# A change to a kernel

A Trainium2 kernel in raw Bass. Each change is traced through the code before it is run; then its result is given, and at the end why.

## The inputs

From the reference program:

~~~python
kernel_name = 'mk_gnn_preln_d2_gnn_r8_f81a59'
~~~

The reference program's inputs, by name, type and shape:

~~~text
x: float32 [6250, 256]
src: int32 [100000]
dst: int32 [100000]
edge_attr_256: float32 [100000, 256]
L0_gnn_u: float32 [64, 256]
L0_gnn_Wq: float32 [256, 256]
L0_gnn_bq: float32 [256]
L0_gnn_Wk: float32 [256, 256]
L0_gnn_bk: float32 [256]
L0_gnn_Wv: float32 [256, 256]
L0_gnn_bv: float32 [256]
L0_gnn_Wo: float32 [256, 256]
L0_gnn_bo: float32 [256]
L0_gnn_W1: float32 [256, 768]
L0_gnn_b1: float32 [256]
L0_gnn_W2: float32 [256, 256]
L0_gnn_b2: float32 [256]
L1_gnn_W1: float32 [256, 256]
L1_gnn_b1: float32 [256]
L1_gnn_Wn: float32 [512, 256]
L1_gnn_bn: float32 [256]
L1_gnn_w_param: float32 [256]
L1_gnn_b_param: float32 [256]
~~~

## The kernel

This version passes the check below. Parts that the changes do not touch are left out, as marked.

~~~python
import itertools
from contextlib import ExitStack
import concourse.bass as bass
from concourse import mybir
F32, F16 = mybir.dt.float32, mybir.dt.float16
I32, I16 = mybir.dt.int32, mybir.dt.int16
ALU = mybir.AluOpType
ACT = mybir.ActivationFunctionType
AX = mybir.AxisListType.X
P = 128
N, E, D = 6250, 100000, 256
HEADS = 8
DH = D // HEADS
KD = D // P
# ... lines 15 to 18 left out
SW = 128
NWS = -(-N // SW)
GROUPS = 5
SPREAD = 1
G1 = GROUPS - SPREAD
SORTS = G1 + GROUPS
EG = E // GROUPS
KP = 125
COLS = EG // KP
# ... lines 28 to 37 left out
SLOTS, TB = 5, 4
BEATS = -(-TILES // TB)
OHS = 12
# ... lines 41 to 55 stand in the diff
TURN_ATOM = FINAL_ATOM + 5
BIAS_ATOM = FINAL_ATOM + 9
ATOMS = FINAL_ATOM + 13
# ... lines 59 to 67 left out
EBLK = EB * P
EBLKS = -(-SPREAD * EG // EBLK)
# ... lines 70 to 82 left out
FIRST = 13
WBLOCK = 6
# ... lines 85 to 89 left out
VECS = ["bq", "bk", "bv", "bo", "b1", "lb1", "wp", "bp"]
class Chain:
    def __init__(self, eng, sem, base=0):
        self.eng, self.sem, self.base, self.n = eng, sem, base, 0
# ... lines 94 to 96 left out
    def sync(self):
        self.eng.wait_ge(self.sem, self.base + self.n)
    def do(self, ins):
        self.mark(ins)
        self.sync()
def gnn_program(nc, a, out):
    ctx = ExitStack()
    with ctx:
        def sb(name, shape, dt=F32):
            return ctx.enter_context(nc.sbuf_tensor(name, shape, dt))
        def sem(name):
            return ctx.enter_context(nc.semaphore(name))
        y0_dram = nc.dram_tensor("y0_scratch", (NW, P, CH), F32).ap()
# ... lines 110 to 115 stand in the diff
        store = sb("store", [P, (NW + 2 * CHB) * CH])
        oh = sb("oh", [P, CHB * CH])
        dist = sb("dist", [P, 2 * CH])
        msk = sb("msk", [P, NWS * COLS], F16)
        cum = sb("cum", [P, NWS * COLS], F16)
        hits = sb("hits", [P, BATCH * P], F16)
        win = sb("win", [P, SORTS * COLS], F16)
        v1 = sb("v1", [P, SORTS * COLS], F16)
        v2 = sb("v2", [P, SORTS * COLS], F16)
# ... lines 125 to 139 left out
        w1bT = sb("w1bT", [P, KD * D])
        w2T = sb("w2T", [P, KD * D])
# ... lines 142 to 145 left out
        ident = sb("ident", [P, P])
        tri = sb("tri", [P, P])
        ones = sb("ones", [P, P])
        zr = sb("zr", [P, BOTH], F16)
# ... lines 150 to 162 stand in the diff
        wexp = sb("wexp", [P, KD])
        rwexp = sb("rwexp", [P, KD])
        kv = sb("kv", [P, 2, KD])
        maskh = sb("maskh", [P, KD, HEADS])
        k8 = sb("k8", [P, KD, HEADS])
        v8 = sb("v8", [P, KD, HEADS])
        qk = sb("qk", [P, KD, HEADS])
        y9 = sb("y9", [P, KD, HEADS + 1])
        m9 = sb("m9", [HEADS + 1, D])
# ... lines 172 to 180 left out
        bank = [ctx.enter_context(nc.psum_tensor(f"bank{i}", [P, 512], F32)) for i in range(8)]
        pt, pS, pR, pA, pB = bank[0:4], bank[4], bank[5], bank[6], bank[7]
# ... lines 183 to 191 left out
        after = RING * D + BATCH * TILES
# ... lines 193 to 204 left out
        w1_raw, wo_raw, w2_raw = raw([P, 2, 3 * D]), raw([P, 2, D]), raw([P, 2, D])
# ... lines 206 to 208 left out
        vrow = raw([P, P])[0:2 * len(VECS), :]
        keys = msk[:, 0:4 * GROUPS * COLS].bitcast(I32)
# ... lines 211 to 216 stand in the diff
        zeros = pre[:, 0:10 * D]
        at = [0]
# ... lines 219 to 230 left out
        fold = [t[:, 2 * CH * c:2 * CH * (c + 1)].bitcast(F32) for t in (msk, cum) for c in range(FSLOTS // 2)]
        w1aT, w1cT, woT = slot2k(oh, 0), slot2k(oh, 1), slot2k(oh, 2)
# ... lines 233 to 237 left out
        def vec(name, k):
            c = 2 * VECS.index(name) + k
# ... lines 240 to 249 stand in the diff
        s_g = [sem(f"s_rows{b}") for b in range(SLOTS)]
        s_abs, s_oh, s_mm, s_acc = (sem(n) for n in ("s_abs", "s_oh", "s_mm", "s_acc"))
# ... lines 252 to 277 left out
        s_fl = [sem(f"s_y0load{i}") for i in range(CBODIES)]
        s_fs = sem("s_resultstore")
# ... lines 280 to 295 stand in the diff
        WORK = list(itertools.accumulate((job_weight(a) for a in range(ATOMS)), initial=0.0))
        def spread_over(budgets):
# ... lines 298 to 302 left out
        BLOCKS = spread_over([1.0] * (WBLOCK + 1) + [2.0] * (FIRST - WBLOCK - 1) + [0.76] * (EBLKS - 2 - FIRST)) + [range(0)] * 2
# ... lines 304 to 351 left out
        K = slice(0, KP)
        @block.sync
        def _(sp):
            whole = (EBLKS - 1) * EBLK
            sp.dma_start(raw_src[0:EBLKS - 1, :], a["src"][0:whole].rearrange("(r f) -> r f", r=EBLKS - 1)).then_inc(s_src, 16)
            sp.dma_start(raw_src[EBLKS - 1:EBLKS, 0:ELAST * EB], a["src"][whole:SPREAD * EG].unsqueeze(0)).then_inc(s_src, 16)
# ... lines 358 to 364 left out
            for n, key in enumerate(("src", "dst")):
                sp.dma_start(keys[0:KP, n * GROUPS * COLS:(n + 1) * GROUPS * COLS].rearrange("p (g f) -> p g f", g=GROUPS),
                             a[key].rearrange("(g p f) -> p g f", g=GROUPS, p=KP)).then_inc(s_keys, 16)
            for b in range(1, ESLOTS):
                edge_load(b)
            for n, name in enumerate(VECS):
                sp.dma_start(vrow[2 * n:2 * n + 2, :], a[name].rearrange("(k p) -> k p", k=2)).then_inc(s_vec, 16)
# ... lines 372 to 387 left out
            def x_norm(n):
                if n < CHB:
                    sp.wait_ge(s_bn0, NW)
# ... lines 391 to 400 stand in the diff
                if b + ESLOTS < EBLKS:
                    edge_load(b + ESLOTS)
# ... lines 403 to 405 left out
                elif chunk_of(b) is not None and chunk_of(b) + CHB < NW:
# ... lines 407 to 411 left out
            sp.wait_ge(s_z, 1)
            for r in range(COPIES):
# ... lines 414 to 419 stand in the diff
            def x_chunk(n):
                q = n % CHB
# ... lines 422 to 436 left out
            for n in range(NW + 3):
                if n < NW:
                    y0_store(n)
                if 1 <= n <= NW:
# ... lines 441 to 446 stand in the diff
                if n < LASTS:
                    sp.wait_ge(s_fy, n + 1)
# ... lines 449 to 466 left out
        def _(gp):
            gp.memset(zeros, 0.0).then_inc(s_zt, 1)
            gp.iota(rows0[0:KP, :], pattern=[[0, G1], [1, COLS]], base=0, channel_multiplier=COLS).then_inc(s_gi, 1)
            gp.iota(dec_a[:, :], pattern=[[1, 2 * P]], base=0, channel_multiplier=0).then_inc(s_gi, 1)
            gp.iota(dec_b[:, 0:2], pattern=[[P, 2]], base=0, channel_multiplier=1).then_inc(s_gi, 1)
            gp.memset(ones[:, :], 1.0).then_inc(s_gi, 1)
            gp.memset(zr[:, :], 0.0).then_inc(s_gi, 1)
            gp.wait_ge(s_gi, 5)
            gp.affine_select(out=tri[:, :], in_=ones[:, :], compare_op=ALU.is_gt, fill=0.0, base=0,
# ... lines 476 to 481 stand in the diff
                    gp.wait_ge(s_ix, b + 1)
                if j % 2 == 0:
                    gp.wait_ge(s_mg, t // 2 + 1)
                if nth_on_copy(t) == 0:
                    gp.wait_ge(s_zf[r], 16)
                else:
                    gp.wait_ge(s_sa[r], 16 * nth_on_copy(t))
                gp.indirect_dma_start(out=aggc_dram[r][:, :], out_offset=bass.IndirectOffsetOnAxis(ap=idx1[:, b, j:j + 1], axis=0),
                                      in_=merged[:, t // 2 % MSLOTS, (t % 2) * D:(t % 2 + 1) * D], in_offset=None,
                                      compute_op=ALU.add).then_inc(s_sa[r], 16)
            for r in range(COPIES):
                gp.wait_ge(s_sa[r], 16 * sum(copy_of(t) == r for t in range(ETILES)))
            gp.sem_inc(s_z, 1)
            gp.wait_ge(s_a1, 2 + NW)
            gp.wait_ge(s_ps, 16 * NW)
            def fold_piece(to, by, n):
                into, off = (aggc_dram[r].rearrange("(p c) f -> p (c f)", p=P)[:, n * PIECE:(n + 1) * PIECE] for r in (to, by))
                gp.dma_start(into, off, accum_op=ALU.add).then_inc(s_fa, 16)
            def gathers(table_dram, g):
                gp.wait_ge(s_dec, g + 1)
                stage = 0 if g < G1 else 1
                for t in range(TILES):
# ... lines 504 to 510 left out
                    if done:
                        gp.wait_ge(s_mm, done)
# ... lines 513 to 516 left out
                    if t % 8 == 7 and g < 2 and n < PIECES:
                        if g and n == 0:
                            gp.wait_ge(s_fa, 16 * PIECES)
# ... lines 520 to 522 left out
            def clear(n):
                gp.wait_ge(s_ys[n % CHB], 16 * (n // CHB) + 16)
                gp.memset(agg[:, n * CH:(n + 1) * CH], 0.0).then_inc(s_z2, 1)
            for n in range(NW):
                gp.wait_ge(s_h2, n + 1)
                at = agg[:, n * CH:(n + 1) * CH]
                gp.tensor_tensor(at, at, slot2k(ring, n % CHB), ALU.add).then_inc(s_y0, 1)
# ... lines 530 to 533 left out
            for q in range(CHB):
                gp.wait_ge(s_gs[q], 16 * CBODIES)
            gp.wait_ge(s_hs, 16 * NW)
            for g in range(G1, SORTS):
                gathers(g_dram[:, :], g)
            for n in range(LASTS):
                if n % CHB == 0:
                    gp.wait_ge(s_fl[n // CHB], 16 * CHB)
                    gp.wait_ge(s_nr, n // CHB + 1)
# ... lines 543 to 546 left out
                gp.wait_ge(s_o, n + 1)
                at = pre[:, n * CH:(n + 1) * CH]
                gp.tensor_tensor(at, at, agg[:, n * CH:(n + 1) * CH], ALU.add).then_inc(s_fy, 1)
        @block.scalar
        def _(act):
            act.wait_ge(s_zt, 1)
            for r in range(2):
                act.dma_start(aggc_dram[r].rearrange("(p c e) f -> p c (e f)", p=P, c=5),
                              zeros.unsqueeze(1).to_broadcast([P, 5, 10 * D])).then_inc(s_zf[r], 16)
# ... lines 556 to 558 left out
            act.dma_start(w1_raw, a["w1"].rearrange("(k p) f -> p k f", p=P)).then_inc(s_w, 16)
            act.dma_start(wo_raw, a["wo"].rearrange("(k p) f -> p k f", p=P)).then_inc(s_w, 16)
            act.dma_start(w2_raw, a["w2"].rearrange("(k p) f -> p k f", p=P)).then_inc(s_w, 16)
            act.dma_start(wq_raw, a["wq"].rearrange("(k p) f -> p k f", p=P)).then_inc(s_w, 16)
            for r in range(2, COPIES):
# ... lines 564 to 573 stand in the diff
                xq = slot2k(ring, n % CHB)
                for j in range(2):
                    k = n * 2 + j
# ... lines 577 to 579 left out
            def h_out(n):
                act.wait_ge(s_tp, n + CHB + 1)
                act.copy(slot2k(ring, CHB + n % 2), pt[0][:, :]).then_inc(s_hT, 1)
            def weights_out(n):
                act.wait_ge(s_wtr, n + 1)
                act.copy(w9[0:HEADS, n % 2, :], pt[0][0:HEADS, 0:WIN]).then_inc(s_w9, 1)
# ... lines 586 to 600 left out
            for b in range(EBLKS):
                n, last = chunk_of(b), after_chunk(b)
                if b == WBLOCK:
                    weights_ready()
                if b == FIRST - 1:
# ... lines 606 to 612 stand in the diff
                    act.activation(soft[:, 1, last % 2, :], soft[:, 0, last % 2, :], ACT.Exp).then_inc(s_e, 1)
                if n is not None:
                    h_out(n)
# ... lines 616 to 657 left out
            act.wait_ge(s_rank, G1 + 1)
# ... lines 659 to 732 left out
        def _(dve):
            def ts(o, i, a1, a2, o0, o1=None):
                return dve.tensor_scalar(o, i, a1, a2, o0, o1) if o1 is not None else dve.tensor_scalar(o, i, a1, a2, o0)
# ... lines 736 to 742 left out
            dve.wait_ge(s_gi, CONSTS)
# ... lines 744 to 755 left out
            dve.sem_inc(s_rows, 1)
            dve.wait_ge(s_srct, 1)
            pc.do(dve.tensor_copy(scol[:, :, :], pS[:, 0:ETILES].rearrange("p (j b) -> p j b", j=EB)))
            pc.mark(ts(dcol[:, :, :], scol[:, :, :], trash[:, :], None, ALU.subtract))
            pc.do(ts(key16[:, :, :], scol[:, :, :], float(KEY0), None, ALU.add))
            pc.do(dve.tensor_copy(skey[:, :, :], key16.bitcast(F16)[:, :, :]))
            dve.sem_inc(s_scol, 1)
            dve.wait_ge(s_keys, 32)
            pc.do(ts(part_a[K, :], sort_keys[K, :], 7, None, ALU.logical_shift_right))
            pc.do(dve.tensor_copy(win[K, :], part_a[K, :]))
            pc.do(ts(v2i[K, :], sort_keys[K, :], float(KEY0), None, ALU.add))
            half = G1 * COLS
# ... lines 768 to 776 stand in the diff
                        pc.mark(dve.tensor_tensor(dot[:, k, :], w[:, k, :], u_bc, ALU.mult))
                    pc.sync()
                    pc.do(dve.tensor_reduce(kv[:, n, :], dot, AX, ALU.add))
                    c = 2 * VECS.index(bias)
                    pc.do(dve.tensor_tensor(kv[:, n, :], kv[:, n, :], vcol[:, c:c + 2], ALU.add))
# ... lines 782 to 802 stand in the diff
                me, mo, qe, qo = (st[:, :, c] for c in (1, 4, 2, 5))
                pc.mark(dve.tensor_tensor(mean[:, :], me, mo, ALU.add))
                pc.mark(dve.tensor_tensor(var[:, :], me, mo, ALU.subtract))
                pc.mark(dve.tensor_tensor(nmr[:, :], qe, qo, ALU.add))
                pc.sync()
                pc.mark(dve.tensor_tensor(var[:, :], var[:, :], var[:, :], ALU.mult))
                pc.mark(ts(mean[:, :], mean[:, :], 0.5, None, ALU.mult))
                pc.mark(ts(nmr[:, :], nmr[:, :], 1.0 / D, EPS, ALU.mult, ALU.add))
                pc.sync()
                pc.do(dve.scalar_tensor_tensor(out=var[:, :], in0=var[:, :], scalar=0.25, in1=nmr[:, :],
                                               op0=ALU.mult, op1=ALU.add))
                dve.sem_inc(s_var, 1)
                dve.wait_ge(s_sq, which)
                pc.do(dve.reciprocal(rstd[:, :], rstd[:, :]))
                pc.do(dve.scalar_tensor_tensor(out=nmr[:, :], in0=mean[:, :], scalar=-1.0, in1=rstd[:, :],
# ... lines 818 to 853 stand in the diff
                    do(dve.tensor_tensor(cmpw[:, :, 0:NWS], iotac[:, :].unsqueeze(2).to_broadcast([P, 2, NWS]),
                                         firstj[:, :].unsqueeze(1).to_broadcast([P, 2, NWS]), ALU.is_ge))
                elif n == PLACE_ATOM + 7:
# ... lines 857 to 867 stand in the diff
                elif n == SPLIT_ATOM:
                    do(ts(dec_c[K, :], place[K, :], 7, None, ALU.logical_shift_right))
                    do(ts(place[K, :], place[K, :], P - 1, None, ALU.bitwise_and))
                elif n == SPLIT_ATOM + 1:
                    do(dve.tensor_copy(rtab[K, :], place[K, :]))
                    do(dve.tensor_copy(ttab[K, :], dec_c[K, :]))
                elif n == SPLIT_ATOM + 2:
                    pass
                elif n == SPLIT_ATOM + 3:
                    dve.sem_inc(s_rank, 1)
            first = Chain(dve, s_sort)
            def column_atom(sig, n):
# ... lines 880 to 893 left out
                elif op == 1:
                    if at:
                        dve.wait_ge(s_col, at)
                    dve.tensor_tensor(grid(hits[K, :], P), numbers(P), pairs(rtab, 0)(P), ALU.is_equal).then_inc(s_hit, 1)
# ... lines 898 to 903 left out
            def final_atom(sig, n):
                w128 = pR[:, 128:128 + JT]
                if n == 0:
                    dve.wait_ge(s_offr, sig + 1)
                    dve.scalar_tensor_tensor(out=jobtile, in0=w128, scalar=-1.0 / SW, in1=dec_a[:, 0:JT],
                                             op0=ALU.mult, op1=ALU.add).then_inc(s_lag, 1)
                    ts(off_all[:, sig % 2 * JW:sig % 2 * JW + JT], pR[0:1, 128:128 + JT], float(D // SW), None, ALU.mult)
                elif n == 1:
# ... lines 912 to 915 left out
                    ts(lagr[:, :], jobtile[0:1, :], float(sig * TILES), None, ALU.add).then_inc(s_lag, 1)
                elif n == 2:
                    dve.wait_ge(s_lag, 4 * sig + 2)
                    ts(lagr[:, :], lagr[:, :], RING - 1, None, ALU.bitwise_and).then_inc(s_lag, 1)
                elif n == 3:
                    dve.wait_ge(s_scat, sig + 1)
                    dve.tensor_copy(code[:, :], pS[:, 0:TILES]).then_inc(s_code, 1)
                    dve.tensor_copy(node16, pS[:, NLOC:NLOC + TILES]).then_inc(s_code, 1)
                    dve.wait_ge(s_lag, 4 * sig + 3)
                    ts(slot_all[:, sig % 2 * JW:sig % 2 * JW + JT], lagr[:, :], 8, None, ALU.logical_shift_left).then_inc(s_lag, 1)
                elif n == 4:
                    dve.wait_ge(s_code, 2 * sig + 1)
                    base = (SPREAD + sig) * EG if sig < G1 else 0
                    ts(idx_all[:, sig % 2 * TILES:(sig % 2 + 1) * TILES], codei[:, :], float(base - KEY0), float(base),
                       ALU.add, ALU.max).then_inc(s_dec, 1)
                    dve.wait_ge(s_code, 2 * sig + 2)
                    ts(nodes, node16i, float(KEY0), None, ALU.subtract).then_inc(s_node, 1)
                elif n == BIAS_ATOM - FINAL_ATOM - 1:
                    dve.wait_ge(s_turn, sig + 1)
                    dve.tensor_copy(turned[:, 0, :], pS[:, TURN:TURN + P])
                    dve.tensor_copy(turned[0:TREST, 1, :], pR[0:TREST, TURN:TURN + P]).then_inc(s_node, 1)
                elif n == ATOMS - FINAL_ATOM - 1:
# ... lines 938 to 940 left out
                    dve.sem_inc(s_off, 1)
# ... lines 942 to 949 left out
            def add_job(g, p):
# ... lines 951 to 964 left out
                dve.tensor_tensor(to, pt[n % TB][:, 0:D], to, ALU.add).wait_op(s_mm, n + 1, "sem-ge").then_inc(s_acc, 1)
# ... lines 966 to 987 left out
            def first_rows(b):
                dve.wait_ge(s_same, b + 1)
                dve.scalar_tensor_tensor(out=firsts[:, :, b], in0=seen[:, :, b], scalar=1.5, in1=dcol[:, :, b],
                                         op0=ALU.is_lt, op1=ALU.mult).then_inc(s_first, 1)
            def targets(b):
                dve.wait_ge(s_first, b + 1)
                ts(idx1[:, b, :], firsts[:, :, b], trash[:, :], None, ALU.add).then_inc(s_ix, 1)
# ... lines 995 to 999 left out
            def scores(n):
                dve.wait_ge(s_sc, n + 1)
                sc, d = soft[:, 2, n % 2, :].rearrange("p (j h) -> p j h", j=2), soft[:, 0, n % 2, :]
                dve.scalar_tensor_tensor(out=sc, in0=pt[0][:, 0:2 * HEADS].rearrange("p (j h) -> p j h", j=2),
                                         scalar=float(DH) ** -0.5, in1=sbias[:, :, :], op0=ALU.mult, op1=ALU.add).then_inc(s_scv, 1)
                dve.wait_ge(s_scv, n + 2)
                dve.tensor_tensor(d, soft[:, 2, n % 2, :], soft[:, 2, n % 2, :], ALU.subtract).then_inc(s_d, 1)
            def weights(n):
# ... lines 1008 to 1010 left out
                dve.tensor_tensor(soft[:, 1, n % 2, :], soft[:, 1, n % 2, :], soft[:, 2, n % 2, :], ALU.mult).then_inc(s_wg, 1)
# ... lines 1012 to 1040 left out
            def fold_in(n):
                dve.wait_ge(s_fc[n % FSLOTS], loads_before(n % FSLOTS) + 16 * (n // FSLOTS + 1))
                at = agg[:, n * CH:(n + 1) * CH]
                dve.tensor_tensor(at, fold[n % FSLOTS], at, ALU.add).then_inc(s_fi, 1)
            def add_sums(n):
# ... lines 1046 to 1048 left out
                dve.tensor_tensor(pc_, pt[n % 2][:, :], pc_, ALU.add).then_inc(s_t1, 1)
# ... lines 1050 to 1053 left out
            for n in range(NW):
# ... lines 1055 to 1062 left out
                dve.tensor_tensor(x2, x2, b2bc[:, :].unsqueeze(1).to_broadcast([P, 2, D]), ALU.add).then_inc(s_xb, 1)
                dve.wait_ge(s_xb, n + 1)
                dve.wait_ge(s_p2, n + 1)
                dve.tensor_tensor(agg[:, n * CH:(n + 1) * CH], pt[2 + n % 2][:, :], xq, ALU.add).then_inc(s_x1, 1)
# ... lines 1067 to 1072 left out
            def h2_out(n):
                dve.wait_ge(s_t2, n + 1)
                dve.tensor_copy(slot2k(oh, n % CHB), pt[n % 2][:, :]).then_inc(s_h2T, 1)
# ... lines 1076 to 1098 left out
            def ratio(n):
# ... lines 1100 to 1102 left out
                ts(slot2k(ring, q), sums_at[q][:, :], 1e-6, 0.9999999, ALU.max, ALU.min).then_inc(s_v4, 1)
            def unsigmoid(n):
                q = n % CHB
                dve.wait_ge(s_lnd, n + 1)
                dve.tensor_tensor(slot2k(ring, q), slot2k(ring, q), slot2k(oh, q), ALU.subtract).then_inc(s_dif, 1)
# ... lines 1108 to 1112 left out
            def bundle(n):
                dve.wait_ge(s_bm, n + CHB + 1)
                bc = bnbc[:, :].unsqueeze(1).to_broadcast([P, 2, D])
                dve.tensor_tensor(agg[:, n * CH:(n + 1) * CH].rearrange("p (j f) -> p j f", j=2),
                                  pt[n % CHB % 2][:, :].rearrange("p (j f) -> p j f", j=2), bc, ALU.add).then_inc(s_bd, 1)
            def scale(n):
# ... lines 1119 to 1123 left out
                ts(rtop[:, at], tops[:, at], 1e-30, None, ALU.max).then_inc(s_top, 1)
                dve.wait_ge(s_top, 2 * n + 2)
                dve.reciprocal(rtop[:, at], rtop[:, at]).then_inc(s_tr, 1)
            def norm_in(i):
                dve.wait_ge(s_sqd, CHB * (i + 1))
                at = slice(i * 2 * CHB, (i + 1) * 2 * CHB)
                ts(var[:, at], ss[:, at], 2.0 ** -100, None, ALU.max).then_inc(s_nv, 1)
            def norm_out(i):
# ... lines 1132 to 1138 left out
                dve.tensor_tensor(rstd[:, at], var[:, at], nmr[:, at], ALU.mult).then_inc(s_nr, 1)
# ... lines 1140 to 1157 left out
            for n in range(LASTS, NW):
                dve.wait_ge(s_o2, n - LASTS + 1)
                at = pre[:, n * CH:(n + 1) * CH]
                dve.tensor_tensor(at, at, agg[:, n * CH:(n + 1) * CH], ALU.add).then_inc(s_fy2, 1)
        @block.tensor
        def _(pe):
            for s, n in ((s_tp, CHB), (s_scv, 1), (s_a1, 2),
                         (s_pv, 2), (s_bm, CHB), (s_bd, 2)):
                pe.sem_inc(s, n)
            def mm(o, l, r, start, stop, skip=False):
                return pe.matmul(o, l, r, start=start, stop=stop, skip_group_check=skip)
            pe.wait_ge(s_gi, CONSTS)
            pe.wait_ge(s_rows, 1)
            for j in range(EB):
                r = pe.transpose(pS[:, j * EBLKS:(j + 1) * EBLKS],
# ... lines 1173 to 1212 stand in the diff
            def job_windows(alone):
                for j in range(2):
                    width = min(P, JT - j * P)
                    r = mm(pR[:, 128 + j * P:128 + j * P + width], w2c[:, j:j + 1].to_broadcast([P, P]), ident[:, 0:width],
                           alone, alone or j == 1, not alone)
                return r
            def turn_nodes(sig):
                pe.wait_ge(s_node, 2 * sig + 1)
                pe.transpose(pS[:, TURN:TURN + P], nodes[:, 0:P], ident[:, :])
                pe.transpose(pR[0:TREST, TURN:TURN + P], nodes[:, P:TILES], ident[:, :]).then_inc(s_turn, 1)
            def job_biases(sig):
                pe.wait_ge(s_pick, sig + 1)
                pe.wait_ge(s_node, 2 * sig + 2)
                mm(pR[:, 128:128 + JT], turned[:, 0, :], pick[:, 0, :], True, False, True)
# ... lines 1227 to 1232 stand in the diff
            def close_slots():
                mm(pS[:, 0:BOTH], zr[:, 0:P], zr[:, :], False, True, True).then_inc(s_scat, 1)
            def columns(sig, batch):
# ... lines 1236 to 1240 left out
                for a in range(BATCH // 2):
                    for i in range(2):
                        mm(pS[:, 0:TILES], column(ohr[K, b, 0, :], a, i), column(tmov[K, b, :], a, i), False, False, True)
# ... lines 1244 to 1252 stand in the diff
                if n >= 0 and n % COLUMN_OPS == COLUMN_OPS - 1 and n // COLUMN_OPS < BATCHES:
                    columns(sig, n // COLUMN_OPS)
# ... lines 1255 to 1258 left out
                elif a == BIAS_ATOM:
# ... lines 1260 to 1319 left out
            for b in range(EBLKS):
                n = chunk_of(b)
                atoms = BLOCKS[b]
                half = len(atoms) // 2
                if b == WBLOCK:
# ... lines 1325 to 1331 stand in the diff
                    weight_transpose(n - 1)
                elif n is None and chunk_of(b - CSTEP) == NW - 1:
                    weight_transpose(NW - 1)
                for k in atoms[:half]:
                    sort_atom(0, k)
                if b + 1 < EBLKS:
# ... lines 1338 to 1458 left out
            def bundle_product(n):
# ... lines 1460 to 1463 left out
                for j in range(2):
                    for k in range(2 * KD):
                        src = slot2k(ring, CHB + q) if k < KD else slot2k(ring, q)
# ... lines 1467 to 1493 left out
~~~

## The check

Each version is built for the chip and then run in the instruction-level simulator with its race detector on. The run must end, and the outputs must be finite and agree with the reference within bounds. A version can fail by a data race, a semaphore race, a deadlock, NaN or inf, wrong values, a read of memory that it has not written, or a refusal by the build. The simulator fills memory that was never written with NaN and refuses most reads of bytes that still belong to an earlier tile. The race detector takes semaphore waits and drains, with what follows from them, as order. Queue order serves between TensorE's matmuls and transposes, except in the row-tile case below; on another engine it does not order a compute instruction's write after an earlier compute instruction's read, whatever the distance. It also counts as data races, when nothing orders them, two engines on one PSUM bank and 32-partition quadrant, reads included; two matmuls from different row tiles of one tiling mode into one bank and quadrant; and two Pool instructions in which different Q7 cores both read or both write the same 16 partitions, the cores being counted from each operand's start partition. A wait on an engine's compute instruction covers its earlier compute instructions. Most reads of SBUF or PSUM bytes last written under another tensor's name are refused, padding included.

## Change 1, to the kernel above

~~~diff
--- before.py
+++ after.py
@@ -41,15 +41,16 @@
 QUAD = 4
 SEGS = 7
 WSEG = NWS // SEGS
-SLOTW = 2
 BATCH = 4
 BATCHES = COLS // BATCH
 COLUMN_OPS = 4
-SCAN_ATOM = SEGS
-COUNT_ATOM = SCAN_ATOM + -(-NWS // SLOTW)
-PLACE_ATOM = COUNT_ATOM + 2
-SLOT_ATOM = PLACE_ATOM + 9
-TREE_ATOM = SLOT_ATOM + -(-NWS // SLOTW)
+COUNT_ATOM = SEGS
+CC_ATOM = COUNT_ATOM + 3
+PLACE_ATOM = CC_ATOM + 5
+PRE_ATOM = PLACE_ATOM + 13
+PW = 3
+PRES = -(-NWS // PW)
+TREE_ATOM = PRE_ATOM + PRES
 SPLIT_ATOM = TREE_ATOM + 8
 RANK_ATOMS = SPLIT_ATOM + 4
 FINAL_ATOM = RANK_ATOMS + BATCHES * COLUMN_OPS + 5
@@ -110,6 +111,7 @@
         aggc_dram = [nc.dram_tensor(f"agg_copy{r}", (AROWS, D), F32).ap() for r in range(COPIES)]
         pre_dram = nc.dram_tensor("pre_scratch", (NW, P, CH), F32).ap()
         ht_dram = nc.dram_tensor("ht_scratch", (NW, P, CH), F32).ap()
+        brow_dram = nc.dram_tensor("column_starts", (2, NWS * COLS), F16).ap()
         g_dram = nc.dram_tensor("g_table", (NBLK * P, D), F32).ap()
         g_chunks = g_dram.rearrange("(c j p) f -> c p j f", p=P, j=2)
         agg = sb("agg", [P, NW * CH])
@@ -150,13 +152,14 @@
         iota1 = sb("iota1", [P, SW])
         iota2 = sb("iota2", [P, JT, 2], F16)
         iotac = sb("iotac", [P, 2])
-        cnt = sb("cnt", [P, NWS])
+        tri16 = sb("tri16", [P, P], F16)
+        pick16 = sb("pick16", [P, 2 * NWS - 1], F16)
+        startc = sb("startc", [P, 1])
         toti = sb("toti", [P, NWS], I32)
         totf = sb("totf", [P, NWS])
         endr = sb("endr", [P, NWS])
         startr = sb("startr", [P, NWS])
         firstj = sb("firstj", [P, NWS])
-        adj = sb("adj", [P, NWS])
         cmpw = sb("cmpw", [P, 2, NWS + 1])
         w2c = sb("w2c", [P, 2])
         vcol = sb("vcol", [P, 2 * len(VECS)])
@@ -211,6 +214,10 @@
         sort_keys = keys[:, SPREAD * COLS:2 * GROUPS * COLS]
         rows0 = msk[:, 4 * GROUPS * COLS:4 * GROUPS * COLS + 2 * G1 * COLS].bitcast(I32)
         part_a = cum[:, 0:2 * SORTS * COLS].bitcast(I32)
+        cumf = cum[:, :].bitcast(F32)
+        colcnt, colend, colstart = (cumf[0:NWS, n * COLS:(n + 1) * COLS] for n in range(3))
+        diag = cumf[0:NWS, 3 * COLS:3 * COLS + NWS]
+        brow = cum[0:NWS, 8 * COLS:10 * COLS]
         v2i = v2[:, :].bitcast(I16)
         v1i = v1[:, :].bitcast(I16)
         codei = code[:, :].bitcast(I16)
@@ -240,10 +247,14 @@
             return vcol[:, c:c + 1]
         s_keys, s_w, s_w3, s_vec = (sem(n) for n in ("s_keys", "s_w", "s_w3", "s_vec"))
         s_gi, s_p = sem("s_gpconst"), sem("s_vprologue")
-        s_vt, s_vc, s_wt, s_wtc, s_we = sem("s_vt"), sem("s_vc"), sem("s_wt"), sem("s_wtc"), sem("s_we")
-        s_k8, s_qk, s_qkc, s_y, s_yc, s_m, s_mc = (sem(n) for n in
-                                                    ("s_k8", "s_qk", "s_qkc", "s_y", "s_yc", "s_m", "s_mc"))
+        s_wt, s_wtc, s_we = sem("s_wt"), sem("s_wtc"), sem("s_we")
+        s_attv, s_attp = sem("s_attention_vector"), sem("s_attention_tensor")
+        VC, K8, QKC, YC, MC = range(1, 6)
+        VT, QK, Y, M = range(1, 5)
         s_sort, s_cnt, s_pre, s_w2, s_offr = (sem(n) for n in ("s_sort", "s_cnt", "s_pre", "s_w2", "s_offr"))
+        s_mask, s_cc, s_start, s_startd, s_startl = (sem(n) for n in
+                                                     ("s_mask", "s_colcount", "s_colstart", "s_startstore", "s_startload"))
+        s_pf, s_pfd = sem("s_prefix"), sem("s_placed")
         s_col, s_colmm, s_scat, s_dec = (sem(n) for n in ("s_col", "s_colmm", "s_scat", "s_dec"))
         s_hit, s_code, s_lag = sem("s_hit"), sem("s_code"), sem("s_lag")
         s_node, s_pick, s_turn, s_nl = (sem(n) for n in ("s_node", "s_pick", "s_turn", "s_jobbias"))
@@ -280,16 +291,14 @@
         s_o, s_fy, s_bn0, s_v4 = (sem(n) for n in ("s_o", "s_fy", "s_bn0", "s_v4"))
         s_o2, s_fy2 = sem("s_relu2"), sem("s_result2")
         s_top, s_tr = sem("s_top"), sem("s_rowscale")
-        CONSTS = 7
+        CONSTS = 10
         def job_weight(a):
-            if a < SCAN_ATOM:
-                return 0.75
             if a < COUNT_ATOM:
-                return 0.8
-            if SLOT_ATOM <= a < TREE_ATOM:
-                return 0.75
+                return 1.4
+            if PRE_ATOM <= a < TREE_ATOM:
+                return 0.65
             if a < RANK_ATOMS:
-                return 0.6 if TREE_ATOM <= a < SPLIT_ATOM else 0.25
+                return 0.6 if TREE_ATOM <= a < SPLIT_ATOM else 0.35
             if a < FINAL_ATOM - 5:
                 return 0.42
             return 0.3
@@ -391,10 +400,19 @@
                 else:
                     sp.wait_ge(s_tp, n - CHB + 1 + CHB)
                 x_rows(n)
+            def column_starts(sig):
+                sp.wait_ge(s_start, sig + 1)
+                sp.dma_start(brow_dram.rearrange("r (w c) -> w r c", w=NWS),
+                             brow.rearrange("w (r c) -> w r c", r=2)).then_inc(s_startd, 16)
+                sp.wait_ge(s_startd, 16 * (sig + 1))
+                sp.dma_start(msk[KP:KP + 2, :], brow_dram[:, :]).then_inc(s_startl, 16)
+            starts_block = next(b for b in range(EBLKS) if PLACE_ATOM + 3 in BLOCKS[b])
             def pre_store(n):
                 sp.wait_ge(s_pv, 2 + n + 1)
                 sp.dma_start(pre_dram[n], pre[:, n * CH:(n + 1) * CH]).then_inc(s_ps, 16)
             for b in range(EBLKS):
+                if b == starts_block:
+                    column_starts(0)
                 for n in (2 * b + CHB, 2 * b + CHB + 1):
                     if n < NW:
                         x_stat(n)
@@ -414,6 +432,8 @@
                 for n in range(sum(FILLS[:r]), sum(FILLS[:r + 1])):
                     sp.dma_start(agg[:, n * CH:(n + 1) * CH].rearrange("p (j f) -> p j f", j=2),
                                  aggc_dram[0].rearrange("(c j p) f -> c p j f", p=P, j=2)[n]).then_inc(s_zf[r], 16)
+            for sig in range(1, G1 + 1):
+                column_starts(sig)
             sp.wait_ge(s_a1, 2 + NW)
             sp.wait_ge(s_mm, JOBS1)
             sp.wait_ge(s_ps, 16 * NW)
@@ -441,6 +461,8 @@
                     ht_store(n - 1)
                 if n >= 3:
                     g_store(n - 3)
+            for sig in range(G1 + 1, SORTS):
+                column_starts(sig)
             sp.wait_ge(s_mm, len(ORDER))
             sp.wait_ge(s_hs, 16 * NW)
             def result(n):
@@ -476,6 +498,11 @@
                              pattern=[[1, P]], channel_multiplier=-1).then_inc(s_gi, 1)
             gp.affine_select(out=ident[:, :], in_=ones[:, :], compare_op=ALU.is_equal, fill=0.0, base=0,
                              pattern=[[1, P]], channel_multiplier=-1).then_inc(s_gi, 1)
+            gp.memset(pick16[:, :], 0.0).then_inc(s_gi, 1)
+            gp.wait_ge(s_gi, 8)
+            gp.memset(pick16[:, NWS - 1:NWS], 1.0).then_inc(s_gi, 1)
+            gp.affine_select(out=tri16[:, :], in_=tri[:, :], compare_op=ALU.is_gt, fill=1.0, base=KP,
+                             pattern=[[0, P]], channel_multiplier=-1).then_inc(s_gi, 1)
             for t in range(ETILES):
                 b, j, r = t // EB, t % EB, copy_of(t)
                 if j == 0:
@@ -564,10 +591,10 @@
                 act.dma_start(aggc_dram[r].rearrange("(p c e) f -> p c (e f)", p=P, c=5),
                               zeros.unsqueeze(1).to_broadcast([P, 5, 10 * D])).then_inc(s_zf[r], 16)
             def weights_ready():
-                for n, (dst, src) in enumerate(((w1aT, pt[0]), (w1bT, pt[2]), (w1cT, pt[3]), (w2T, pS), (woT, pt[0]))):
+                for n, (dst, src) in enumerate(((w1aT, pt[0]), (w1bT, pt[2]), (w1cT, pt[3]), (w2T, pt[2]), (woT, pt[0]))):
                     act.wait_ge(s_wt, n + 1)
                     act.copy(dst[:, 0:CH] if n in (0, 2, 4) else dst[:, :], src[:, :]).then_inc(s_wtc, 1)
-                act.wait_ge(s_vc, 1)
+                act.wait_ge(s_attv, VC)
                 act.activation(wexp[:, :], vcol[:, 2 * VECS.index("wp"):2 * VECS.index("wp") + 2], ACT.Exp).then_inc(s_we, 1)
             def norm_relu(n):
                 act.wait_ge(s_xl[n % CHB], XLOADS + 16 * (n // CHB) + 16)
@@ -606,7 +633,7 @@
                     act.wait_ge(s_var, 1)
                     act.activation(rstd[:, :], var[:, :], ACT.Sqrt).then_inc(s_sq, 1)
                     act.wait_ge(s_ln, 1)
-                    act.wait_ge(s_qkc, 1)
+                    act.wait_ge(s_attv, QKC)
                     norm_relu(0)
                 if last is not None:
                     act.wait_ge(s_d, last + 1)
@@ -768,9 +795,9 @@
             pc.mark(ts(v1i[K, 0:half], rows0[K, :], float(KEY0), None, ALU.add))
             pc.do(ts(v1i[K, half:], keys[K, 0:GROUPS * COLS], float(KEY0), None, ALU.add))
             def weights_ready():
-                dve.wait_ge(s_vt, 1)
-                dve.tensor_copy(vcol[:, :], pR[:, 0:2 * len(VECS)]).then_inc(s_vc, 1)
-                dve.wait_ge(s_vc, 1)
+                dve.wait_ge(s_attp, VT)
+                dve.tensor_copy(vcol[:, :], pR[:, 0:2 * len(VECS)]).then_inc(s_attv, 1)
+                dve.wait_ge(s_attv, VC)
                 dve.wait_ge(s_w, 16 * 7)
                 for n, (w, bias, dst) in enumerate(((wk_raw, "bk", k8), (wv_raw, "bv", v8))):
                     for k in range(KD):
@@ -782,21 +809,21 @@
                     for k in range(KD):
                         pc.mark(ts(dst[:, k, :], maskh[:, k, :], kv[:, n, k:k + 1], None, ALU.mult))
                     pc.sync()
-                dve.sem_inc(s_k8, 1)
-                dve.wait_ge(s_qk, 1)
+                dve.sem_inc(s_attv, 1)
+                dve.wait_ge(s_attp, QK)
                 pc.mark(dve.tensor_copy(qk[:, :, :], pR[:, 384:384 + KD * HEADS].rearrange("p (k h) -> p k h", k=KD)))
                 for j in range(2):
                     pc.mark(ts(sbias[:, j, :], pR[:, 416:416 + HEADS], float(DH) ** -0.5, None, ALU.mult))
                 pc.sync()
-                dve.sem_inc(s_qkc, 1)
-                dve.wait_ge(s_y, 1)
+                dve.sem_inc(s_attv, 1)
+                dve.wait_ge(s_attp, Y)
                 pc.mark(dve.tensor_copy(y9[:, :, 0:HEADS], pR[:, 448:448 + KD * HEADS].rearrange("p (k h) -> p k h", k=KD)))
                 for k in range(KD):
                     pc.mark(dve.tensor_copy(y9[:, k, HEADS:HEADS + 1], vec("bo", k)))
                 pc.sync()
-                dve.sem_inc(s_yc, 1)
-                dve.wait_ge(s_m, 1)
-                dve.tensor_copy(m9[:, :], pt[2][0:HEADS + 1, 0:D]).then_inc(s_mc, 1)
+                dve.sem_inc(s_attv, 1)
+                dve.wait_ge(s_attp, M)
+                dve.tensor_copy(m9[:, :], pt[2][0:HEADS + 1, 0:D]).then_inc(s_attv, 1)
                 dve.wait_ge(s_we, 1)
                 pc.do(dve.reciprocal(rwexp[:, :], wexp[:, :]))
             def ln_coefs(which):
@@ -818,36 +845,46 @@
                                                op0=ALU.mult, op1=ALU.mult))
                 dve.sem_inc(s_ln, 1)
             m3 = msk[K, :].rearrange("p (w f) -> p w f", w=NWS)
-            c3 = cum[K, :].rearrange("p (w f) -> p w f", w=NWS)
             p3 = cum[K, :].bitcast(I16).rearrange("p (w f) -> p w f", w=NWS)
             def rank_atom(sig, chain, n):
                 do = chain.mark
                 cols = slice(sig * COLS, (sig + 1) * COLS)
-                if not (n < SCAN_ATOM or SCAN_ATOM < n < COUNT_ATOM or SLOT_ATOM < n < TREE_ATOM):
+                if not (n < CC_ATOM or PRE_ATOM < n < TREE_ATOM):
                     chain.sync()
-                if n < SCAN_ATOM:
-                    for w in range(n * WSEG, (n + 1) * WSEG):
-                        do(ts(m3[:, w, :], win[K, cols], float(w), None, ALU.is_equal))
-                elif n < COUNT_ATOM:
-                    for w in range((n - SCAN_ATOM) * SLOTW, min((n - SCAN_ATOM) * SLOTW + SLOTW, NWS)):
-                        do(dve.tensor_tensor_scan(c3[:, w, :], m3[:, w, :], m3[:, w, :], 0.0, ALU.add, ALU.max))
-                elif n == COUNT_ATOM:
-                    dve.tensor_copy(cnt[K, :], c3[:, :, COLS - 1]).then_inc(s_cnt, 1)
-                elif n == COUNT_ATOM + 1:
+                if n < COUNT_ATOM:
+                    w0 = n * WSEG
+                    r = dve.tensor_tensor(m3[:, w0:w0 + WSEG, :].rearrange("p w (f i) -> p w f i", i=2),
+                                          win[K, cols].rearrange("p (f i) -> p f i", i=2).unsqueeze(1).to_broadcast([KP, WSEG, COLS // 2, 2]),
+                                          iota2[K, w0:w0 + WSEG, :].unsqueeze(2).to_broadcast([KP, WSEG, COLS // 2, 2]), ALU.is_equal)
+                    r.then_inc(s_mask, 1)
+                elif n < CC_ATOM:
+                    pass
+                elif n == CC_ATOM:
+                    dve.wait_ge(s_cc, sig + 1)
+                    do(dve.tensor_copy(colcnt, pS[0:NWS, 0:COLS]))
+                elif n == CC_ATOM + 1:
+                    do(dve.tensor_tensor_scan(colend, colcnt, colcnt, 0.0, ALU.add, ALU.max))
+                elif n == CC_ATOM + 2:
+                    ts(diag, ident[0:NWS, 0:NWS], colend[:, COLS - 1:COLS], None, ALU.mult).then_inc(s_cnt, 1)
+                elif n == CC_ATOM + 3:
+                    do(dve.tensor_tensor(colstart, colend, colcnt, ALU.subtract))
+                elif n == CC_ATOM + 4:
                     pass
                 elif n == PLACE_ATOM:
                     dve.wait_ge(s_pre, sig + 1)
                     do(dve.tensor_copy(totf[:, :], pR[:, 64:64 + NWS]))
+                    do(dve.tensor_copy(startc[0:NWS, :], pR[0:NWS, 0:1]))
                 elif n == PLACE_ATOM + 1:
+                    do(ts(colstart, colstart, startc[0:NWS, :], None, ALU.add))
                     do(dve.tensor_tensor_scan(endr[:, :], totf[:, :], totf[:, :], 0.0, ALU.add, ALU.max))
                 elif n == PLACE_ATOM + 2:
+                    do(dve.tensor_copy(brow[:, 0:COLS], colstart))
                     do(dve.tensor_tensor(startr[:, :], endr[:, :], totf[:, :], ALU.subtract))
                 elif n == PLACE_ATOM + 3:
+                    dve.tensor_tensor(brow[:, COLS:], colstart, brow[:, 0:COLS], ALU.subtract).then_inc(s_start, 1)
                     do(dve.tensor_copy(toti[:, :], startr[:, :]))
-                    do(dve.tensor_tensor(adj[K, :], pR[K, 0:NWS], startr[K, :], ALU.add))
                 elif n == PLACE_ATOM + 4:
                     do(ts(toti[:, :], toti[:, :], 7, None, ALU.logical_shift_right))
-                    do(ts(adj[K, :], adj[K, :], 1.0, None, ALU.subtract))
                 elif n == PLACE_ATOM + 5:
                     do(dve.tensor_tensor(firstj[:, :], toti[:, :], dec_a[:, 0:NWS], ALU.add))
                 elif n == PLACE_ATOM + 6:
@@ -857,11 +894,17 @@
                     do(dve.tensor_reduce(w2c[:, :], cmpw[:, :, 0:NWS], AX, ALU.add))
                 elif n == PLACE_ATOM + 8:
                     ts(w2c[:, :], w2c[:, :], float(SW), float(SW), ALU.mult, ALU.subtract).then_inc(s_w2, 1)
+                elif n < PRE_ATOM:
+                    pass
                 elif n < TREE_ATOM:
-                    for w in range((n - SLOT_ATOM) * SLOTW, min((n - SLOT_ATOM) * SLOTW + SLOTW, NWS)):
-                        do(dve.scalar_tensor_tensor(out=p3[:, w, :], in0=c3[:, w, :], scalar=adj[K, w:w + 1],
-                                                    in1=m3[:, w, :], op0=ALU.add, op1=ALU.mult))
+                    i = n - PRE_ATOM
+                    w0, w1 = i * PW, min(i * PW + PW, NWS)
+                    dve.wait_ge(s_pf, sig * PRES + i + 1)
+                    dve.tensor_tensor(cum[K, w0 * COLS:w1 * COLS].bitcast(I16), (pS, pR)[i % 2][K, 0:(w1 - w0) * COLS],
+                                      msk[K, w0 * COLS:w1 * COLS], ALU.mult).then_inc(s_pfd, 1)
                 elif n < SPLIT_ATOM:
+                    if n == TREE_ATOM:
+                        dve.wait_ge(s_pfd, (sig + 1) * PRES)
                     to, count, by = ((0, 12, 24), (12, 12, 24), (0, 12, 12), (0, 6, 6), (0, 3, 3), (0, 1, 48), (1, 1, 1), (0, 1, 1))[n - TREE_ATOM]
                     target = place[K, :].unsqueeze(1) if n == SPLIT_ATOM - 1 else p3[:, to:to + count, :]
                     do(dve.tensor_tensor(target, p3[:, to:to + count, :], p3[:, to + by:to + by + count, :], ALU.add))
@@ -1173,40 +1216,58 @@
                                  src_rows[0:EBLKS, :].rearrange("r (p j) -> r j p", j=EB)[:, j, :], ident[0:EBLKS, 0:EBLKS])
             r.then_inc(s_srct, 1)
             def weights_ready():
+                pe.wait_ge(s_pfd, len(range(PRE_ATOM, min(BLOCKS[WBLOCK].start, TREE_ATOM))))
                 pe.wait_ge(s_vec, 16 * len(VECS))
                 nv = 2 * len(VECS)
-                pe.transpose(pR[:, 0:nv], vrow[:, :], ident[0:nv, 0:nv]).then_inc(s_vt, 1)
+                pe.transpose(pR[:, 0:nv], vrow[:, :], ident[0:nv, 0:nv]).then_inc(s_attp, 1)
                 pe.wait_ge(s_w, 16 * 7)
-                for n, (w, c0, p) in enumerate(((w1_raw, 0, pt[0]), (w1_raw, 2, pt[2]), (w1_raw, 4, pt[3]), (w2_raw, 0, pS),
+                for n, (w, c0, p) in enumerate(((w1_raw, 0, pt[0]), (w1_raw, 2, pt[2]), (w1_raw, 4, pt[3]), (w2_raw, 0, pt[2]),
                                                 (wo_raw, 0, pt[0]))):
-                    if n == 4:
-                        pe.wait_ge(s_wtc, 1)
+                    if n >= 3:
+                        pe.wait_ge(s_wtc, 2)
                     for k in range(KD):
                         for m in range(KD):
                             r = pe.transpose(p[:, k * D + m * P:k * D + (m + 1) * P], w[:, m, (c0 + k) * P:(c0 + k + 1) * P],
                                              ident[:, :])
                     r.then_inc(s_wt, 1)
-                pe.wait_ge(s_k8, 1)
+                pe.wait_ge(s_attv, K8)
                 for b in range(KD):
                     for k in range(KD):
                         mm(pR[:, 384 + b * HEADS:384 + (b + 1) * HEADS], wq_raw[:, k, b * P:(b + 1) * P], k8[:, k, :], k == 0, k == 1)
                 for k in range(KD):
                     r = mm(pR[:, 416:416 + HEADS], vec("bq", k).to_broadcast([P, P]), k8[:, k, :], k == 0, k == 1)
-                r.then_inc(s_qk, 1)
+                r.then_inc(s_attp, 1)
                 pe.wait_ge(s_wtc, 5)
-                pe.wait_ge(s_qkc, 1)
+                pe.wait_ge(s_attv, QKC)
                 for b in range(KD):
                     for k in range(KD):
                         r = mm(pR[:, 448 + b * HEADS:448 + (b + 1) * HEADS], wT(woT, k, b), v8[:, k, :], k == 0, k == 1)
-                r.then_inc(s_y, 1)
-                pe.wait_ge(s_yc, 1)
+                r.then_inc(s_attp, 1)
+                pe.wait_ge(s_attv, YC)
                 for b in range(KD):
                     r = mm(pt[2][0:HEADS + 1, 0:D], y9[:, b, :], wTk(w1cT, b), b == 0, b == 1)
-                r.then_inc(s_m, 1)
+                r.then_inc(s_attp, 1)
+            def column_counts(sig, part):
+                pe.wait_ge(s_mask, sig * SEGS + part + 1)
+                for w in range(part * WSEG, (part + 1) * WSEG):
+                    r = mm(pS[0:NWS, 0:COLS], pick16[K, NWS - 1 - w:2 * NWS - 1 - w], msk[K, w * COLS:(w + 1) * COLS],
+                           w == 0, w == NWS - 1, True)
+                if part == SEGS - 1:
+                    r.then_inc(s_cc, 1)
             def rank_sums(sig):
                 pe.wait_ge(s_cnt, sig + 1)
-                mm(pR[0:KP, 0:NWS], tri[0:KP, 0:KP], cnt[0:KP, :], True, True)
-                mm(pR[:, 64:64 + NWS], ones[0:KP, :], cnt[0:KP, :], True, True).then_inc(s_pre, 1)
+                mm(pR[0:NWS, 0:1], tri[0:NWS, 0:NWS], colend[:, COLS - 1:COLS], True, True)
+                mm(pR[:, 64:64 + NWS], ones[0:NWS, :], diag, True, True).then_inc(s_pre, 1)
+            def led(sig, a):
+                return a if sig == 0 and a == BLOCKS[WBLOCK].start else a - 1
+            def prefix(sig, i):
+                w0, w1 = i * PW, min(i * PW + PW, NWS)
+                if i == 0:
+                    pe.wait_ge(s_startl, 16 * (sig + 1))
+                elif i >= 2:
+                    pe.wait_ge(s_pfd, sig * PRES + i - 1)
+                mm((pS, pR)[i % 2][K, 0:(w1 - w0) * COLS], tri16[0:KP + 2, 0:KP], msk[0:KP + 2, w0 * COLS:w1 * COLS], True, True
+                   ).then_inc(s_pf, 1)
             def rank_offsets(sig):
                 pe.wait_ge(s_w2, sig + 1)
                 job_windows(True).then_inc(s_offr, 1)
@@ -1227,6 +1288,7 @@
                 mm(pR[:, 128:128 + JT], turned[0:TREST, 1, :], pick[0:TREST, 1, :], False, False, True)
                 job_windows(False).then_inc(s_nl, 1)
             def open_slots(sig):
+                pe.wait_ge(s_pfd, (sig + 1) * PRES)
                 if sig:
                     pe.wait_ge(s_dec, sig)
                 mm(pS[:, 0:BOTH], zr[:, 0:P], zr[:, :], True, False, True)
@@ -1244,9 +1306,15 @@
                         r = mm(pS[:, NLOC:NLOC + TILES], column(ohr[K, b, 1, :], a, i), column(tmov[K, b, :], a, i), False, False, True)
                 r.then_inc(s_colmm, 1)
             def sort_atom(sig, a):
-                if a == COUNT_ATOM + 2:
+                if 1 <= a <= SEGS:
+                    column_counts(sig, a - 1)
+                elif a == CC_ATOM + 3:
                     rank_sums(sig)
-                elif a == RANK_ATOMS:
+                if PRE_ATOM <= a < TREE_ATOM and led(sig, a) == a:
+                    prefix(sig, a - PRE_ATOM)
+                if PRE_ATOM <= a + 1 < TREE_ATOM and led(sig, a + 1) == a:
+                    prefix(sig, a + 1 - PRE_ATOM)
+                if a == RANK_ATOMS:
                     open_slots(sig)
                     rank_offsets(sig)
                 n = a - RANK_ATOMS - LAG
@@ -1325,7 +1393,7 @@
                     weights_ready()
                 if n is not None:
                     if n == 0:
-                        pe.wait_ge(s_mc, 1)
+                        pe.wait_ge(s_attv, MC)
                     h_transpose(n)
                 sum_rows(b)
                 if n:
~~~

### Trace

1. The diff, in order.
 - Constants: SCAN/SLOT atoms go. COUNT=7, CC=10, PLACE=15, PRE=28, PRES=17, TREE=45, SPLIT=53, RANK_ATOMS=57, FINAL=222.
 - `brow_dram` (2, 7840) F16 is new.
 - `tri16`, `pick16` [P,97] and `startc` are new; `cnt` and `adj` go.
 - Views of `cum`: three 160-column F32 rows, `diag`, `brow`.
 - Nine attention semaphores become `s_attv` and `s_attp`; seven sort semaphores are new.
 - CONSTS goes from 7 to 10; job weights change.
 - SP: `column_starts` in three places. Pool: three constant instructions.
 - ACT: w2 now comes out of `pt[2]`, waits are renamed. DVE: renamed waits, new rank atoms.
 - PE: `column_counts`, `rank_sums`, `prefix`, `led`, waits in `weights_ready` and `open_slots`, MC.

2. Views. NWS=49, COLS=160, and `cum` has 7840 halves. In halves: colcnt 0:320, colend 320:640, colstart 640:960, diag 960:1058, brow 1280:1600. They are disjoint and in bounds. SBUF adds 256+194+4 bytes and drops 392, so growth is small. Semaphores are nine out, nine in.

3. Pool constants. `s_gi` counts rows0, dec_a, dec_b, ones, zr = 5, tri and ident 7, pick16 memset 8. The wait at 8 covers tri and the memset, and the last two give 10 = CONSTS. `pick16[K, 48-w:97-w]` has its one at output row w: columns 48:97 for w=0, 0:49 for w=48. `tri16` keeps tri where 125-p>0 and is 1.0 in rows 125 and 126.

4. Masks. Operands are [125,7,80,2], iota2 with step 0 over 80 pairs. All are F16 in SBUF. Sort 0 overwrites keys/rows0 after `pc.do(ts(v1i[K, half:]...` has waited. For later sorts, are old reads of `msk` finished? DVE's multiplies are covered by `dve.wait_ge(s_pfd, (sig + 1) * PRES)` at TREE, and PE's reads by `s_pf`, awaited before each multiply. Closed.

5. Column counts. PE atom a runs part a-1, waiting `s_mask >= 7*sig+a`. Part 0 opens pS with start at w=0, and w=48 stops and signals `s_cc`. DVE reads at CC=10, after PE's atom 7. Earlier DVE reads of pS (scol, code, turned) precede the mask instruction, whose wait covers them.

6. Totals. CC copies, CC+1 scans after a sync, CC+2 writes diag and signals `s_cnt`, and PE `rank_sums` runs at atom 13. `tri[0:49,0:49]` times the totals gives exclusive starts; ones times diag gives each total on all partitions. DVE reads both at PLACE after `s_pre`. colstart = colend-colcnt+startc, at most 20000. The F16 high part rounds by at most 8, and the remainder is an exact small integer. Together they restore the start in FP32.

7. DMA round trip. The store puts [49,2,160] into (2,7840), `s_startd` reaches 16(sig+1), then rows 125:127 of msk load. Who wrote those rows before the matmul reads them? This load, all 7840 columns, awaited by `pe.wait_ge(s_startl, 16 * (sig + 1))`. The next store waits on a later `s_start`, which follows the tree, `s_pf` and this load, so `brow_dram` is not overwritten early.

8. Prefix banks. i=0 uses pS, i=1 pR, i=16 pS with 160 columns; others use 480. i=2 waits `s_pfd` 17sig+1, so item 0 has left pS; i=16 waits 17sig+15, so item 14 has left. For i=1, DVE's pR reads at PLACE precede `s_start`, hence the load PE waited for. Item 2 writes halves 960:1440 over diag and brow: diag's reader is behind `s_pre`, brow's behind `s_startd`, through `s_pf`. Position is start plus earlier partitions in that column: 0-based, distinct, within I16. Order inside a window changes, but the places stay a permutation.

9. Progress. PE issues prefix i at atom PRE+i-1 and needs item i-2, which DVE runs at PRE+i-2. With a WBLOCK start at 28, prefixes 0 and 1 both issue at 28, and neither waits on `s_pfd`. SP stops at `starts_block` for DVE's atom 18, while the edge loads for the next blocks were issued ahead. For sorts 1 to 4, SP waits before its `s_a1` wait; ACT's `s_rank` wait at G1+1 stands ahead of the middle phase, consistent with sort 4 being over. Sorts 5 to 8 come after SP's NW+3 loop. No cycle is visible.

10. `weights_ready`. Does w2 overwrite an unread `pt[2]`? PE waits `s_wtc >= 2`, so w1bT has been copied; slot 4 needs only copy 1. M waits for 5. DVE raises `s_attv` in order VC, K8, QKC, YC, MC = 1 to 5, and PE raises `s_attp` 1 to 4. Each semaphore has a single incrementing engine. pR's last reader, y9, is before YC, which PE awaits.

11. Can PE's vector transpose hit pR while DVE reads it at PLACE? Total work is 107.0, budgets with 40 blocks (EB=4, inferred from left-out lines) total 38, so block 6 starts near 16.9: atom 27 (16.8) or 28 (17.15). The added `s_pfd` wait is then for 0. PLACE has work 12.6, in block 4 (11.26 to 14.08). What separates them is block 5's handshakes between PE and DVE in `sum_rows` and the edge work, which are left out. If PE awaits any DVE product of block 5, the read is covered. No printed line shows a race, nor closes this fully.

12. Tail. `open_slots` waits for all 17 multiplies before pS and pR are reused. TREE folds the 49 windows as before. Folds into msk and cum follow `s_rank`, which is behind every PE read.

13. Weighing: the riskiest new accesses are the prefix matmuls over msk rows 125 and 126 and the two alternating banks, closed by `s_startl` and by `s_pfd` two items back. The one open point is the pR reuse in block 6, two blocks after its reader. The forecast is that the version passes, with a small chance of a race there.

Verdict before the run: it passes the check (chance of passing: 75 in 100).

### Result

The version failed with a data race.

~~~text
PsumBankConflict: PSUM bank conflict (core 0): PE WRITE(bank5) and the earlier DVE READ(bank5) both use PSUM bank 5, partitions 0-31, and nothing orders them: the earlier instruction is DVE instruction #93 and engine PE is only synchronized with DVE instructions through #89.
Prior Instruction I-16433 : DVE TensorCopy out=[dt.float32@startc_set:[[1, 49], [1, 1]]] in=[dt.float32@bank5_set:[[512, 49], [1, 1]]]  update:S[s_sort]++1
Current Instruction I-37300 :  PE Matmult wait:S[s_vec]>=128 out=[dt.float32@bank5_set:[[512, 128], [1, 16]]] in=[dt.float32@ident_set:[[128, 16], [1, 16]], dt.float32@store_set+12288:[[17920, 16], [1, 128]]] start_tensor_calc=True stop_tensor_calc=True is_transpose=True tile_size=(32, 128) tile_position=(0, 0)  update:S[s_attention_tensor]++1
~~~

## Trying a fix

Step 11: `startc`'s copy at PLACE, DVE #93, reads `pR` (bank5); the vector transpose overwrites it with PE synchronized only through #89. The new `s_pfd` wait evidently counts zero. PE needs a later DVE signal: `s_start`, raised at PLACE+3, before block 6 by step 11's budgets.

~~~diff
--- before.py
+++ after.py
@@ -1217,4 +1217,5 @@
             r.then_inc(s_srct, 1)
             def weights_ready():
+                pe.wait_ge(s_start, 1)
                 pe.wait_ge(s_pfd, len(range(PRE_ATOM, min(BLOCKS[WBLOCK].start, TREE_ATOM))))
                 pe.wait_ge(s_vec, 16 * len(VECS))
~~~

The first `s_start` follows both PLACE reads of `pR` on DVE, so the wait orders the transpose after them. Its inputs, `s_cc` and `s_pre`, come from PE atoms 7 and 13, ahead of block 6, so no cycle is expected. No storage or semaphore is added. The remaining risk is a later fault in the alternating prefix banks or the start-row transfers, which this early stop could have hidden. Chance of passing: 82 in 100.

The patched version passed the check.

The run confirms that `pe.wait_ge(s_start, 1)` cures this conflict; the patched version was not run on a chip. The message bears out the try's zero count, since any counted multiply would come after DVE #93; its "before block 6" rests on the left-out `EB` and `spread_over`. The wait reaches three atoms past the reads, giving up PE's freedom to transpose earlier. It is also unconditional: were block 6 to start before `rank_sums` at atom 13, it would deadlock. It would also deadlock if DVE reached its own `weights_ready`, which waits for this transpose and whose call is left out, before atom 18. A change to the job weights has to keep that order.

## Why change 1 failed

Two engines on one bank and quadrant need an order, by the check and by the Trainium skill's PSUM page, which calls a simultaneous access `PSUM_COLLISION`. Before the change, by the same inferred budgets, counting work of 5.25 + 20 put `rank_sums` and its readers after block 6, which began near 19.8. The change brought the `PLACE` reads ahead of it, to work 12.6 against 16.9. A late read would also take transposed vectors as starts. A chip is exposed; whether its timing meets them is not run.

The trace in hindsight. Step 11 had the right pair, then let it go with "If PE awaits any DVE product of block 5, the read is covered". That supposed a wait that no printed line holds. The printed `weights_ready` has only the zero wait, `s_vec` and `s_w` near the transpose, and neither DMA count follows a DVE read. On the printed lines the pair was unordered, and step 13 should have ranked it as the fault instead of a small chance.

Step 8's cover for the PLACE reads, `totf` and `startc`, through `s_start` and the load, holds for the prefix matmuls, since they are behind `s_startl`; it does not reach the transpose issued before them.

To carry over. When a change moves work across a fixed point that shares a PSUM bank, recompute which side each reader falls on, and evaluate any computed wait count: a wait for 0 orders nothing. An unseen handshake does not count as an order until its line is found.
